# A change to a kernel

A Trainium2 kernel in Tile for eight cores. Each change is traced through the code before it is run; then its result is given, and at the end why.

## The inputs

From the reference program:

~~~python
kernel_name = 'mk_macaron_d1_jaxref_r8_287038'
~~~

The reference program's inputs, by name, type and shape, before any split over the cores:

~~~text
L0_attn_x: bfloat16 [4, 512, 128]
L0_attn_w_qkv: bfloat16 [384, 128]
L0_attn_w_o: bfloat16 [128, 128]
L0_ffn_Wqkv: bfloat16 [6, 128, 3072]
L0_ffn_q_scale: bfloat16 [6, 64]
L0_ffn_k_scale: bfloat16 [6, 64]
L0_ffn_Wo: bfloat16 [6, 1024, 128]
L0_ffn_ln_g: bfloat16 [6, 128]
L0_ffn_ln_b: bfloat16 [6, 128]
L0_ffn_W1: bfloat16 [6, 128, 682]
L0_ffn_b1: bfloat16 [6, 682]
L0_ffn_W2: bfloat16 [6, 341, 128]
L0_ffn_b2: bfloat16 [6, 128]
~~~

## The kernel

This version passes the check below. Parts that the changes do not touch are left out, as marked.

~~~python
import numpy as np
import ml_dtypes
from concourse import bass, mybir
from concourse.libnrt import (
    PhysicalAddress,
    get_dma_mask_from_physical,
    logical_to_physical_core_id,
)
F32 = mybir.dt.float32
BF = mybir.dt.bfloat16
ACT = mybir.ActivationFunctionType
ALU = mybir.AluOpType
AX = mybir.AxisListType
ET = mybir.EngineType
NB = ml_dtypes.bfloat16
DEPTH, HEADS, DH, W = 6, 16, 64, 32
DIN = 341
def input_shard_spec():
    return {}
def _tables():
# ... lines 21 to 31 stand in the diff
    for b in (0, 64):
        for d in range(32):
            R[b + d + 32, b + d] = -1.0
            R[b + d, b + d + 32] = 1.0
    c["rot"] = R.astype(NB)
    c["eye"] = np.eye(128, dtype=np.float32).astype(NB)
    c["cen"] = (np.eye(128) - 1.0 / 128).astype(NB)
    c["avg"] = np.full((128, 128), 1.0 / 128, np.float32).astype(NB)
    ind = np.zeros((128, 2, 32), np.float32)
    indT = np.zeros((128, 8, 128), np.float32)
    for j in range(8):
        for hp in range(2):
# ... lines 44 to 57 left out
    c["mask"] = m.reshape(128, 512).astype(NB)
    c["mask8"] = np.stack([(m0 if r % 2 == 0 else m).reshape(128, 512) for r in range(8)]).astype(NB)
    par = np.zeros((8, 128, 9), np.float32)
    for r in range(8):
        par[r, :, 0] = r % 2
        par[r, :, 1 + r] = 1.0
# ... lines 64 to 70 stand in the diff
class Plan:
    def __init__(self):
        self.ops = []
# ... lines 74 to 77 left out
    def op(self, eng, dur, fn, r=(), w=(), tab=None, t0=0.0, lag=0.0, after=(), bias=0.0):
        o = Op()
        o.i, o.eng, o.dur, o.fn, o.tab, o.t0, o.lag, o.bias = len(self.ops), eng, dur, fn, tab, t0, lag, bias
        deps = {a.i for a in after if a is not None}
        o.banks_new, o.banks_use = [], []
        for k in r:
            if k in self.lastw:
                deps.add(self.lastw[k])
        for k in w:
            if k in self.lastw:
                deps.add(self.lastw[k])
            deps.update(self.readers.get(k, ()))
        for k in r:
            self.readers.setdefault(k, set()).add(o.i)
        for k in w:
            self.lastw[k] = o.i
            self.readers[k] = set()
        for k in {*r, *w}:
            if k[0] == "#":
                if k not in self.bank_refs:
                    self.bank_refs[k] = 0
                    o.banks_new.append(k)
                self.bank_refs[k] += 1
                o.banks_use.append(k)
        deps.discard(o.i)
        o.deps = deps
        self.ops.append(o)
        return o
    def schedule(self):
        ops = self.ops
        succ = [[] for _ in ops]
        for o in ops:
            for d in o.deps:
                succ[d].append(o.i)
# ... lines 112 to 118 stand in the diff
        free = {e: 0.0 for e in ready}
        bank_free = [0.0] * NBANK
        bank_pool = list(range(NBANK))
        refs = dict(self.bank_refs)
        rel = {}
        tab = None
        left = len(ops)
        order = []
        avail = [o.t0 for o in ops]
        while left:
# ... lines 129 to 150 left out
            if o.tab:
                o.lag = o.lag
                if o.tab != tab:
                    tab = o.tab
# ... lines 155 to 184 left out
def kernel(tc, ins, outs):
    nc = tc.nc
    out = outs[0]
    V, A, G, T = nc.vector, nc.scalar, nc.gpsimd, nc.tensor
    pid = nc.partition_id()
    tabs = {k: nc.inline_tensor(v, name=f"tab_{k}") for k, v in _tables().items()}
    xflat = ins["L0_attn_x"].rearrange("b s d -> (b s) d")
# ... lines 192 to 194 left out
    ):
        def const(name, shape, dt=BF):
            return cp.tile(shape, dt, name=name)
        scratch = {}
        def tmp(name, shape, dt=BF):
            if name not in scratch:
                scratch[name] = cp.tile(shape, dt, name=name)
            return scratch[name]
        banks = [pp.tile([128, 512], F32, name=f"bank{i}") for i in range(NBANK)]
        pl = Plan()
        op = pl.op
# ... lines 206 to 215 stand in the diff
            C[k] = const("c_" + k, [128, n])
            eng.dma_start(out=C[k][:], in_=tabs[k][:, :])
        for k, n in (("eye", 128), ("avg", 128), ("rot", 128)):
            table(nc.scalar, k, n)
        Wq, Wo, W1, W2, Rq, Dq, Rk, Dk, W1g = ([None] * DEPTH for _ in range(9))
        w1i, w2i, wqi, woi = ins["L0_ffn_W1"], ins["L0_ffn_W2"], ins["L0_ffn_Wqkv"], ins["L0_ffn_Wo"]
        for l in range(DEPTH):
            Wq[l] = const(f"wq{l}", [128, 3072])
# ... lines 224 to 230 stand in the diff
            for nm, arr in (("rq", Rq), ("dq", Dq), ("rk", Rk), ("dk", Dk)):
                arr[l] = const(f"{nm}{l}", [128, 128])
# ... lines 233 to 239 stand in the diff
        ind = C["ind"][:].rearrange("p (j h) -> p j h", j=2)
        indT = C["indT"][:].rearrange("p (j h) -> p j h", j=8)
        qsc = const("qsc", [128, DEPTH])
        ksc = const("ksc", [128, DEPTH])
        qsf = const("qsf", [128, DEPTH], F32)
        ksf = const("ksf", [128, DEPTH], F32)
        gb = const("gb", [128, DEPTH])
        bb = const("bb", [128, DEPTH])
        gf = const("gf", [128, DEPTH], F32)
        with nc.allow_non_contiguous_dma(reason="small vectors"):
            for hp in range(2):
                nc.gpsimd.dma_start(out=qsc[64 * hp : 64 * hp + 64, :], in_=ins["L0_ffn_q_scale"].rearrange("l d -> d l"))
# ... lines 252 to 263 stand in the diff
            nc.sync.dma_start(out=W1[l][:, 384:725], in_=w1i[l, :, 341:682])
            nc.sync.dma_start(out=W2[l][:, 0:2, :], in_=w2i[l, 0:256, :].rearrange("(j p) d -> p j d", p=128))
            nc.sync.dma_start(out=W2[l][0:85, 2, :], in_=w2i[l, 256:341, :])
            if l < DEPTH - 1:
                nc.sync.dma_start(out=Wq[l + 1][:], in_=wqi[l + 1])
        wmv = const("wmv", [128, 128])
        wmo = const("wmo", [128, 128])
        nc.sync.dma_start(out=wmv[:], in_=ins["L0_attn_w_qkv"][256:384, :])
        nc.sync.dma_start(out=wmo[:], in_=ins["L0_attn_w_o"][:, :])
        ln16 = const("ln16", [128, 1], F32)
        epst = const("epst", [128, 1], F32)
# ... lines 275 to 299 stand in the diff
            V.memset(GT[t][:, :, 0:1], 0.0)
            V.memset(GT[t][:, :, 129:130], 0.0)
            V.memset(VN[t][:, :, 64:65], 1.0)
            V.memset(VS[t][:, :, 64:65], 1.0)
        esum = const("esum", [128, 8], F32)
        every = const("every", [128, 8, 256])
# ... lines 306 to 309 left out
        op(DVE, 70, lambda: V.tensor_copy(gf[:], gb[:]), w=["gf"])
        def prep(l):
            t0 = 0.0 if l == 0 else 16000.0 * l - 8000.0
            for nm, arr, sc_, src in (("rq", Rq, qsf, "rot"), ("dq", Dq, qsf, "eye"), ("rk", Rk, ksf, "rot"), ("dk", Dk, ksf, "eye")):
                def f(arr=arr, sc_=sc_, src=src):
                    if l == 0:
                        V.tensor_scalar(arr[l][:], C[src][:], sc_[:, l : l + 1], None, ALU.mult)
                    else:
                        G.tensor_scalar(arr[l][:], C[src][:], sc_[:, l : l + 1], None, ALU.mult)
# ... lines 319 to 340 stand in the diff
            op(ACTE, 320, lambda: A.activation(lnsq[:, n0:], lnxc[:, n0:], ACT.Square), r=["lnxc"], w=["lnsq"])
            op(PE, 130, lambda: T.matmul(B(f"#lv{u}")[:, 0:n], C["avg"][:], lnsq[:, n0:], start=True, stop=True), r=["lnsq"], w=[f"#lv{u}"])
# ... lines 343 to 359 stand in the diff
                even, odd = (logical_to_physical_core_id(lo + k, arm.node_id_4) for k in range(2))
                return rank, odd, get_dma_mask_from_physical(even, odd)
# ... lines 362 to 468 stand in the diff
                        sv = [B(s)[:].rearrange("p (e j a) -> p e j a", e=2, j=8) for s in S]
                        for hp in range(2):
                            T.matmul(B(S[hp])[:], C["eye"][:], mk[:], start=True, stop=False)
                        for j in range(8):
# ... lines 473 to 480 stand in the diff
                    O = tmp(f"O{t}", [128, 16, 64])
                    rd = tmp(f"rd{t}", [128, 16], F32)
                    parts = ((0, 6), (6, 6), (12, 4))
                    AVb = [f"#av{b}.{u}" for b in range(3)]
                    tps = f"#tp.{u}"
                    def avv(b):
                        n = parts[b][1]
                        return B(AVb[b])[:, 0 : n * 65].rearrange("p (h d) -> p h d", h=n)
                    def f_av():
                        for ph in range(2):
                            for b, (h0, n) in enumerate(parts):
                                for dh in range(n):
                                    h = h0 + dh
                                    for w in ((0, 1) if ph == 0 else (2, 3)):
# ... lines 495 to 501 stand in the diff
                        def f_tp(b=b, h0=h0, n=n):
                            tp = B(tps)[:].bitcast(BF)
                            for j in range(h0 // 2, (h0 + n) // 2):
                                T.transpose(tp[:, 128 * j : 128 * j + 128], O[:, 2 * j : 2 * j + 2, :].rearrange("p h d -> p (h d)"), C["eye"][:])
                        op(PE, n // 2 * 56, f_tp, r=[f"O{t}{b}"], w=[tps])
                    for b, (j0, nj) in enumerate(((0, 6), (6, 2))):
                        op(ACTE, (nj * 128 + 62) / 1.2, lambda j0=j0, nj=nj: A.activation(OT[t][:, j0 : j0 + nj, 1:129], B(tps)[:].bitcast(BF)[:, 128 * j0 : 128 * (j0 + nj)].rearrange("p (j a) -> p j a", j=nj), ACT.Copy), r=[tps], w=[f"OT{t}{b}"])
                    po = f"#po.{u}"
                    def f_wo():
                        for j in range(8):
                            T.matmul(B(po)[0:64, 0:129], Wo[l][:, j, 0:64], OT[t][:, j, 1:130], start=(j == 0), stop=(j == 7))
                            T.matmul(B(po)[64:128, 0:129], Wo[l][:, j, 64:128], OT[t][:, j, 0:129], start=(j == 0), stop=(j == 7))
                    op(PE, 8 * 57, f_wo, r=[f"OT{t}0", f"OT{t}1"], w=[po])
# ... lines 515 to 521 stand in the diff
                    mr = ["xsM.0"] if t == 0 else ["xsM.1", "xsM.b"]
                    s2, rl, xn = tmp(f"s2{t}", [128, 128]), tmp(f"rl{t}", [128, 128], F32), tmp(f"xn{t}", [128, 128])
                    pc, pv = f"#pc.{u}", f"#pvar.{u}"
                    pg, pa = f"#pg.{u}", f"#pa.{u}"
                    op(PE, 56, lambda: T.matmul(B(pc)[:, 0:128], C["cen"][:], xsM[:, c0 : c0 + 128], start=True, stop=True), r=mr, w=[pc])
                    op(ACTE, 158, lambda: A.activation(s2[:], B(pc)[:, 0:128], ACT.Square), r=[pc], w=[f"s2{t}"])
                    op(PE, 56, lambda: T.matmul(B(pv)[:, 0:128], C["avg"][:], s2[:], start=True, stop=True), r=[f"s2{t}"], w=[pv])
                    op(ACTE, 250, lambda: A.activation(rl[:], B(pv)[:, 0:128], ACT.Ln, bias=epst[:]), r=[pv], w=[f"rl{t}"], tab="E")
                    op(ACTE, 200, lambda: A.activation(rl[:], rl[:], ACT.Exp, scale=-0.5), r=[f"rl{t}"], w=[f"rl{t}"], tab="E")
                    op(DVE, 203, lambda: V.tensor_tensor(xn[:], B(pc)[:, 0:128], rl[:], ALU.mult), r=[pc, f"rl{t}"], w=[f"xn{t}"])
# ... lines 532 to 537 left out
                if part == 2:
                    pg, pa = f"#pg.{u}", f"#pa.{u}"
                    ge = tmp(f"ge{t}", [128, 384])
                    op(ACTE, 375, lambda: A.activation(ge[:], B(pg)[:, 0:384], ACT.Gelu), r=[pg], w=[f"ge{t}"], tab="G", after=[gel[(1, i, "#pg")]])
                    op(DVE, 469, lambda: V.tensor_tensor(GT[t][:, :, 1:129], B(pa)[:, 0:384].rearrange("p (m a) -> p m a", m=3), ge[:].rearrange("p (m a) -> p m a", m=3), ALU.mult), r=[pa, f"ge{t}"], w=[f"GT{t}"])
                    py = f"#py.{u}"
                    def f_w2():
                        T.matmul(B(py)[0:64, 0:129], b2[:, l, 0:64], ones[:, 1:130], start=True, stop=False)
                        T.matmul(B(py)[64:128, 0:129], b2[:, l, 64:128], ones[:, 0:129], start=True, stop=False)
                        for m in range(3):
                            T.matmul(B(py)[0:64, 0:129], W2[l][:, m, 0:64], GT[t][:, m, 1:130], start=False, stop=(m == 2))
# ... lines 549 to 558 stand in the diff
                        tile_layer(0, i, part)
                        tile_layer(1, i, part)
# ... lines 561 to 578 stand in the diff
            op(PE, 60, f_wo_t, w=["#woT"], t0=60000)
            op(DVE, 200, lambda: V.tensor_copy(woT[:], B("#woT")[:].bitcast(BF)[:, 0:128]), r=["#woT"], w=["woT"])
            op(PE, 60, lambda: T.matmul(B("#MT")[:, 0:128], wmv[:], woT[:], start=True, stop=True), r=["woT"], w=["#MT"])
            op(DVE, 200, lambda: V.tensor_copy(MT[:], B("#MT")[:, 0:128]), r=["#MT"], w=["MT"])
            def f_gather():
                inc = cc.remote_dma_broadcast_einops(esum[:], part_[:], remote_sem=s_sum, repeat="R p f -> S p (R f)")
                cc.wait_inc(s_sum, inc, acquire=[esum[:]])
            op(POOL, 300, f_gather, r=["part"], w=["esum"], lag=2500)
            op(DVE, 70, lambda: V.tensor_tensor(es2[:], esum[:], par[:, 1:9], ALU.mult), r=["esum"], w=["es2"])
            op(DVE, 70, lambda: V.reduce_sum(ssum[:], es2[:], axis=AX.X), r=["es2"], w=["ssum"])
# ... lines 589 to 596 stand in the diff
            fin, mine = tmp("fin", [128, 256]), tmp("mine", [128, 256])
            unshift(fin, 0, "fin")
            def f_ft():
                for t in range(2):
                    T.transpose(B("#fT")[:].bitcast(BF)[:, 128 * t : 128 * t + 128], fin[:, 128 * t : 128 * t + 128], C["eye"][:])
            op(PE, 120, f_ft, r=["fin"], w=["#fT"])
            op(DVE, 340, lambda: V.tensor_copy(mine[:], B("#fT")[:].bitcast(BF)[:, 0:256]), r=["#fT"], w=["mine"])
            def f_out():
                inc = cc.remote_dma_broadcast_einops(every[:], mine[:], remote_sem=s_out, repeat="R p f -> S p R f")
                cc.wait_inc(s_out, inc, acquire=[every[:]])
# ... lines 607 to 613 stand in the diff
                        A.preload_act_table_set("natural_log_exp_and_others" if cur == "E" else "gelu_and_others")
                    o.fn()
        oflat = out.rearrange("b s d -> (b s) d")
        for q, eng in enumerate((nc.sync, nc.scalar, nc.gpsimd, nc.sync)):
            eng.dma_start(out=oflat[512 * q : 512 * q + 512, :].rearrange("(r t p) d -> p r t d", p=128, t=2),
                          in_=every[:, 2 * q : 2 * q + 2, :].rearrange("p r (t d) -> p r t d", t=2))
~~~

## The check

Each version is built for the chip and then run in the instruction-level simulator with its race detector on. The run must end, and the outputs must be finite and agree with the reference within bounds. A version can fail by a data race, a semaphore race, a deadlock, NaN or inf, wrong values, a read of memory that it has not written, or a refusal by the build. The simulator fills memory that was never written with NaN and refuses most reads of bytes that still belong to an earlier tile. Tile gives a tile its slot at its first write; tiles of one tag take their slots in the order in which the code first writes them, while other ready work may be reordered; a deadlock over slots is found when the kernel is built. The race detector takes semaphore waits and drains, with what follows from them, as order. Queue order serves between TensorE's matmuls and transposes, except in the row-tile case below; on another engine it does not order a compute instruction's write after an earlier compute instruction's read, whatever the distance. It also counts as data races, when nothing orders them, two engines on one PSUM bank and 32-partition quadrant, reads included; two matmuls from different row tiles of one tiling mode into one bank and quadrant; and two Pool instructions in which different Q7 cores both read or both write the same 16 partitions, the cores being counted from each operand's start partition. A wait on an engine's compute instruction covers its earlier compute instructions. Most reads of SBUF or PSUM bytes last written under another tensor's name are refused, padding included.

## Change 1, to the kernel above

~~~diff
--- before.py
+++ after.py
@@ -21,11 +21,11 @@
     c = {}
     half = np.arange(0, DH, 2, dtype=np.float64)
     inv = 1.0 / 10000.0 ** (half / DH)
-    t = np.arange(-W, 256, dtype=np.float64)
+    t = np.arange(512, dtype=np.float64)
     fr = np.concatenate([inv, inv])[:, None] * t[None, :]
     base = (half + 0.4 * DH) / (1.4 * DH)
-    sc = np.concatenate([base, base])[:, None] ** ((t - 112) / (W // 2))[None, :]
-    d2 = lambda a: np.concatenate([a, a], 0).astype(NB)
+    sc = np.concatenate([base, base])[:, None] ** ((t - 256) / (W // 2))[None, :]
+    d2 = lambda a: np.concatenate([a, a], 0).reshape(128, 2, 256).transpose(1, 0, 2).astype(NB)
     c["qc"], c["qs"] = d2(np.cos(fr) * sc), d2(np.sin(fr) * sc)
     c["kc"], c["ks"] = d2(np.cos(fr) / sc), d2(np.sin(fr) / sc)
     R = np.zeros((128, 128), np.float32)
@@ -64,7 +64,8 @@
         par[r, :, 1 + (r ^ 1)] = 1.0
     c["par8"] = par
     return c
-PE, ACTE, DVE, POOL = ET.PE, ET.Activation, ET.DVE, ET.Pool
+PE, ACTE, DVE, POOL, SPE = ET.PE, ET.Activation, ET.DVE, ET.Pool, ET.SP
+COL = 0.53
 NBANK = 8
 class Op:
     __slots__ = ("i", "eng", "dur", "fn", "deps", "tab", "t0", "banks_new", "banks_use", "lag", "prio", "start", "end", "bias", "nsucc")
@@ -112,7 +113,7 @@
         for o in reversed(ops):
             o.prio = o.dur + o.bias + max([ops[k].prio + self.hop(o, ops[k]) for k in succ[o.i]], default=0.0)
         ndep = [len(o.deps) for o in ops]
-        ready = {e: [] for e in (PE, ACTE, DVE, POOL)}
+        ready = {e: [] for e in (PE, ACTE, DVE, POOL, SPE)}
         for o in ops:
             if not ndep[o.i]:
                 ready[o.eng].append(o.i)
@@ -206,10 +207,10 @@
         def B(key):
             return banks[pl.slot[key]]
         xtok = const("xtok", [128, 2, 128])
-        xhal = const("xhal", [33, 128])
+        xhal = const("xhal", [1, 128])
         par = const("par", [128, 9], F32)
         nc.sync.dma_start(out=xtok[:], in_=xflat[bass.ds(pid * 256, 256), :].rearrange("(t p) d -> p t d", p=128))
-        nc.sync.dma_start(out=xhal[:], in_=xflat[bass.ds((pid // 2) * 512 + 223, 33), :])
+        nc.sync.dma_start(out=xhal[:], in_=xflat[bass.ds((pid // 2) * 512 + 255, 1), :])
         nc.sync.dma_start(out=par[:], in_=tabs["par8"][bass.ds(pid, 1), :, :].rearrange("o p f -> (o p) f"))
         C = {}
         def table(eng, k, n):
@@ -224,7 +225,7 @@
             Wo[l] = const(f"wo{l}", [128, 8, 128])
             W1[l] = const(f"w1_{l}", [128, 768])
             W2[l] = const(f"w2_{l}", [128, 3, 128])
-            W1g[l] = const(f"w1g{l}", [128, 768])
+            W1g[l] = W1[l]
             G.memset(W1[l][:, 341:384], 0.0)
             G.memset(W1[l][:, 725:768], 0.0)
             G.memset(W2[l][:, 2, :], 0.0)
@@ -233,7 +234,10 @@
         nc.sync.dma_start(out=Wq[0][:, 0:1024], in_=wqi[0, :, 0:1024])
         nc.sync.dma_start(out=Wq[0][:, 1024:2048], in_=wqi[0, :, 1024:2048])
         nc.sync.dma_start(out=Wq[0][:, 2048:3072], in_=wqi[0, :, 2048:3072])
-        for k, n in (("qc", 288), ("qs", 288), ("kc", 288), ("ks", 288), ("ind", 64), ("indT", 1024), ("mask", 512), ("cen", 128)):
+        for k in ("qc", "qs", "kc", "ks"):
+            C[k] = const("c_" + k, [128, 256])
+            nc.scalar.dma_start(out=C[k][:], in_=tabs[k][bass.ds(pid % 2, 1), :, :].rearrange("o p f -> (o p) f"))
+        for k, n in (("ind", 64), ("indT", 1024), ("mask", 512), ("cen", 128)):
             table(nc.scalar, k, n)
         mask0 = const("mask0", [128, 512])
         nc.sync.dma_start(out=mask0[:], in_=tabs["mask8"][bass.ds(pid, 1), :, :].rearrange("o p f -> (o p) f"))
@@ -252,12 +256,13 @@
                 nc.gpsimd.dma_start(out=ksc[64 * hp : 64 * hp + 64, :], in_=ins["L0_ffn_k_scale"].rearrange("l d -> d l"))
             nc.sync.dma_start(out=gb[:], in_=ins["L0_ffn_ln_g"].rearrange("l d -> d l"))
             nc.sync.dma_start(out=bb[:], in_=ins["L0_ffn_ln_b"].rearrange("l d -> d l"))
-        b1 = const("b1", [1, DEPTH, 768])
-        b2 = const("b2", [1, DEPTH, 128])
-        G.memset(b1[:], 0.0)
-        nc.sync.dma_start(out=b1[:, :, 0:341], in_=ins["L0_ffn_b1"][:, 0:341].unsqueeze(0))
-        nc.sync.dma_start(out=b1[:, :, 384:725], in_=ins["L0_ffn_b1"][:, 341:682].unsqueeze(0))
-        nc.sync.dma_start(out=b2[:], in_=ins["L0_ffn_b2"][:, :].unsqueeze(0))
+        brow = const("brow", [128, DEPTH, 768])
+        G.memset(brow[:], 0.0)
+        b2 = const("b2", [128, DEPTH, 128])
+        G.memset(b2[:], 0.0)
+        nc.sync.dma_start(out=brow[0:1, :, 0:341], in_=ins["L0_ffn_b1"][:, 0:341].unsqueeze(0))
+        nc.sync.dma_start(out=brow[0:1, :, 384:725], in_=ins["L0_ffn_b1"][:, 341:682].unsqueeze(0))
+        nc.sync.dma_start(out=b2[0:1], in_=ins["L0_ffn_b2"][:, :].unsqueeze(0))
         for l in range(DEPTH):
             nc.sync.dma_start(out=Wo[l][:], in_=woi[l].rearrange("(j p) d -> p j d", p=128))
             nc.sync.dma_start(out=W1[l][:, 0:341], in_=w1i[l, :, 0:341])
@@ -275,25 +280,29 @@
         V.memset(ln16[:], 8.0 * float(np.log(2.0)))
         V.memset(epst[:], 1e-5)
         hs = const("hs", [128, 257], F32)
-        xsA = const("xsA", [128, 289])
+        xsA = const("xsA", [128, 257])
         xsM = const("xsM", [128, 257])
-        xr = const("xr", [128, 289], F32)
+        xr = const("xr", [128, 257], F32)
         OT = [const(f"OT{t}", [128, 8, 130]) for t in range(2)]
         GT = [const(f"GT{t}", [128, 3, 130]) for t in range(2)]
         VN = [const(f"VN{t}", [128, 16, 65]) for t in range(2)]
         VS = [const(f"VS{t}", [128, 16, 65]) for t in range(2)]
-        ones = const("ones", [1, 130])
-        brow = const("brow", [1, DEPTH, 768])
+        ones = const("ones", [128, 130])
         V.memset(ones[:, 1:129], 1.0)
         V.memset(ones[:, 0:1], 0.0)
         V.memset(ones[:, 129:130], 0.0)
         V.memset(hs[:, 0:1], 0.0)
         V.memset(hs[:, 256:257], 0.0)
-        V.memset(xsA[:, 288:289], 0.0)
-        hin = [const(f"hin{i}", [128, 33]) for i in range(11)]
+        V.memset(xsA[:, 256:257], 0.0)
+        hin = [const(f"hin{i}", [128, 1]) for i in range(11)]
+        hK = [const(f"hK{i}", [128, 256]) for i in range(12)]
+        hVt = const("hV", [128, 3, 1040])
+        hV = [hVt[32 * (i % 4) : 32 * (i % 4) + 32, i // 4, :] for i in range(12)]
         hmid = [const(f"hmid{i}", [128, 1]) for i in range(12)]
         for h in hin + hmid:
             V.memset(h[:], 0.0)
+        for h in hK + [hVt]:
+            G.memset(h[:], 0.0)
         for t in range(2):
             V.memset(OT[t][:, :, 0:1], 0.0)
             V.memset(OT[t][:, :, 129:130], 0.0)
@@ -319,22 +328,22 @@
                 op(DVE if l == 0 else POOL, 150 if l == 0 else 400, f, r=["qsf", "ksf"], w=[f"{nm}{l}"], t0=t0 / 2)
             for hf in range(2):
                 bk = f"#bias{l}{hf}"
-                op(PE, 160, lambda hf=hf, bk=bk: T.matmul(B(bk)[0:1, 0:384], bb[:, l : l + 1], W1[l][:, 384 * hf : 384 * hf + 384], start=True, stop=True), w=[bk], t0=t0 + 8000)
-                op(DVE, 460, lambda hf=hf, bk=bk: V.tensor_tensor(brow[:, l, 384 * hf : 384 * hf + 384], B(bk)[0:1, 0:384], b1[:, l, 384 * hf : 384 * hf + 384], ALU.add), r=[bk], w=[f"brow{l}"])
-            op(DVE, 260, lambda: V.tensor_scalar(W1g[l][:], W1[l][:], gf[:, l : l + 1], None, ALU.mult), r=["gf"], w=[f"w1g{l}"], t0=t0 + 8000)
+                op(PE, 200, lambda hf=hf, bk=bk: T.matmul(B(bk)[0:1, 0:384], bb[:, l : l + 1], W1[l][:, 384 * hf : 384 * hf + 384], start=True, stop=True), r=[f"w1raw{l}"], w=[bk], t0=t0 + 8000)
+                op(DVE, 460, lambda hf=hf, bk=bk: V.tensor_tensor(brow[0:1, l, 384 * hf : 384 * hf + 384], B(bk)[0:1, 0:384], brow[0:1, l, 384 * hf : 384 * hf + 384], ALU.add), r=[bk], w=[f"brow{l}"])
+            op(DVE, 260, lambda: V.tensor_scalar(W1g[l][:], W1[l][:], gf[:, l : l + 1], None, ALU.mult), r=["gf"], w=[f"w1g{l}", f"w1raw{l}"], t0=t0 + 8000)
         def xin():
             ps = B("#xT")[:].bitcast(BF)
             for t in range(2):
                 T.transpose(ps[:, 64 + 128 * t : 192 + 128 * t], xtok[:, t, :], C["eye"][:])
-            T.transpose(ps[:, 0:33], xhal[:], C["eye"][0:33, 0:33])
+            T.transpose(ps[:, 0:1], xhal[:], C["eye"][0:1, 0:1])
         op(PE, 200, xin, w=["#xT"])
-        op(DVE, 340, lambda: V.tensor_copy(xr[:, 33:289], B("#xT")[:].bitcast(BF)[:, 64:320]), r=["#xT"], w=["xr"])
-        op(DVE, 100, lambda: V.tensor_scalar(xr[:, 0:33], B("#xT")[:].bitcast(BF)[:, 0:33], par[:, 0:1], None, ALU.mult), r=["#xT"], w=["xr", "xrh"])
+        op(DVE, 340, lambda: V.tensor_copy(xr[:, 1:257], B("#xT")[:].bitcast(BF)[:, 64:320]), r=["#xT"], w=["xr"])
+        op(DVE, 100, lambda: V.tensor_scalar(xr[:, 0:1], B("#xT")[:].bitcast(BF)[:, 0:1], par[:, 0:1], None, ALU.mult), r=["#xT"], w=["xr", "xrh"])
         prep(0)
-        lnxb, lnxc, lnsq, lnr = (tmp(n, [128, 289], d) for n, d in (("lnxb", BF), ("lnxc", F32), ("lnsq", BF), ("lnr", F32)))
+        lnxb, lnxc, lnsq, lnr = (tmp(n, [128, 257], d) for n, d in (("lnxb", BF), ("lnxc", F32), ("lnsq", BF), ("lnr", F32)))
         def boundary_ln(u, own_only=False):
-            n0 = 33 if own_only else 0
-            n = 289 - n0
+            n0 = 1 if own_only else 0
+            n = 257 - n0
             op(DVE, 220, lambda: V.tensor_copy(lnxb[:, n0:], xr[:, n0:]), r=["xr", "xrh"], w=["lnxb"])
             op(PE, 130, lambda: T.matmul(B(f"#lm{u}")[:, 0:n], C["avg"][:], lnxb[:, n0:], start=True, stop=True), r=["lnxb"], w=[f"#lm{u}"])
             op(DVE, 370, lambda: V.tensor_tensor(lnxc[:, n0:], xr[:, n0:], B(f"#lm{u}")[:, 0:n], ALU.subtract), r=["xr", "xrh", f"#lm{u}"], w=["lnxc"])
@@ -343,17 +352,17 @@
             op(ACTE, 400, lambda: A.activation(lnr[:, n0:], B(f"#lv{u}")[:, 0:n], ACT.Ln, bias=epst[:]), r=[f"#lv{u}"], w=["lnr"], tab="E")
             op(ACTE, 320, lambda: A.activation(lnr[:, n0:], lnr[:, n0:], ACT.Exp, scale=-0.5), r=["lnr"], w=["lnr"], tab="E")
         HS = ["hs.0", "hs.1", "hs.b"]
-        XA = ["xsA.h", "xsA.0", "xsA.1", "xsA.b"]
+        XA = ["xsA.0", "xsA.1", "xsA.b"]
         def boundary_write():
             xc, lr = lnxc, lnr
-            op(DVE, 260, lambda: V.tensor_tensor(xsA[0:64, 0:288], xc[0:64, 1:289], lr[0:64, 1:289], ALU.mult), r=["lnxc", "lnr"], w=XA)
-            op(DVE, 260, lambda: V.tensor_tensor(xsA[64:128, 0:289], xc[64:128, 0:289], lr[64:128, 0:289], ALU.mult), r=["lnxc", "lnr"], w=XA)
-            op(POOL, 500, lambda: G.tensor_tensor(hs[0:64, 0:256], xc[0:64, 33:289], lr[0:64, 33:289], ALU.mult), r=["lnxc", "lnr"], w=HS)
-            op(POOL, 500, lambda: G.tensor_tensor(hs[64:128, 1:257], xc[64:128, 33:289], lr[64:128, 33:289], ALU.mult), r=["lnxc", "lnr"], w=HS)
+            op(DVE, 260, lambda: V.tensor_tensor(xsA[0:64, 0:256], xc[0:64, 1:257], lr[0:64, 1:257], ALU.mult), r=["lnxc", "lnr"], w=XA)
+            op(DVE, 260, lambda: V.tensor_tensor(xsA[64:128, 0:257], xc[64:128, 0:257], lr[64:128, 0:257], ALU.mult), r=["lnxc", "lnr"], w=XA)
+            op(POOL, 500, lambda: G.tensor_tensor(hs[0:64, 0:256], xc[0:64, 1:257], lr[0:64, 1:257], ALU.mult), r=["lnxc", "lnr"], w=HS)
+            op(POOL, 500, lambda: G.tensor_tensor(hs[64:128, 1:257], xc[64:128, 1:257], lr[64:128, 1:257], ALU.mult), r=["lnxc", "lnr"], w=HS)
         groups = [list(range(8))]
-        shared = [h[:] for h in hin + hmid] + [esum[:], every[:]]
-        with tc.collective(replica_groups=groups, shared_outs=shared, sems=25) as cc:
-            s_tail, s_mid, (s_sum, s_out) = cc.sems[0:11], cc.sems[11:23], cc.sems[23:25]
+        shared = [h[:] for h in hin + hmid + hK + [hVt]] + [esum[:], every[:]]
+        with tc.collective(replica_groups=groups, shared_outs=shared, sems=37) as cc:
+            s_tail, s_mid, (s_sum, s_out), s_kv = cc.sems[0:11], cc.sems[11:23], cc.sems[23:25], cc.sems[25:37]
             def link(arm):
                 rank = arm.logical % 8
                 lo = arm.logical - arm.logical % 2
@@ -362,107 +371,87 @@
             for arm in tc.SwitchCoreId([ET.Pool], n=128):
                 rank, odd, mask = link(arm)
                 if rank % 2:
-                    for dst, sem in [(h[:], s) for h, s in zip(hin, s_tail)] + [(h[64:128, :], s) for h, s in zip(hmid, s_mid)]:
-                        cc.wait_inc(sem, bin(mask).count("1"), acquire=[dst])
-            def p2p(dst, src, sem):
+                    n = bin(mask).count("1")
+                    for i in range(12):
+                        cc.wait_inc(s_kv[i], 2 * n, acquire=[hK[i][:], hV[i]])
+                        cc.wait_inc(s_mid[i], n, acquire=[hmid[i][64:128, :]])
+                        if i < 11:
+                            cc.wait_inc(s_tail[i], n, acquire=[hin[i][:] if i == 5 else hin[i][64:128, :]])
+            def p2p(sem, *moves):
                 for arm in tc.SwitchCoreId([ET.Pool], n=128):
                     rank, odd, mask = link(arm)
                     if rank % 2 == 0:
                         pa = PhysicalAddress.from_phys(odd, node_id=arm.node_id_4)
-                        cc.remote_dma(dst, src, remote_sem=sem, pid=pa.pnc, routing_id=pa.rid, dma_engine_mask=mask)
+                        for dst, src in moves:
+                            cc.remote_dma(dst, src, remote_sem=sem, pid=pa.pnc, routing_id=pa.rid, dma_engine_mask=mask)
             gel = {}
             def tile_layer(t, i, part):
                 l = i % DEPTH
                 c0 = 128 * t
-                kl = 0 if t == 0 else 32
-                nk = 160 - kl
                 u = f"{t}.{i}"
-                kT, qT = tmp(f"kT{t}", [128, 8, 160]), tmp(f"qT{t}", [128, 8, 128])
-                tl = f"t{t}"
-                xsr = ["xsA.h", "xsA.0"] if t == 0 else ["xsA.1", "xsA.b"]
+                kT = tmp("kT", [128, 288, 8])
+                qT = tmp(f"qT{t}", [128, 8, 128])
+                xk = ["xsA.0"] if t == 0 else ["xsA.1", "xsA.b"]
+                xs = xsA[:, c0 : c0 + 128]
                 if part == 0:
                     if t == 0 and i not in (0, 6):
-                        op(DVE, 70, lambda: V.tensor_copy(xsA[:, 0:32], hin[i - 1][:, 0:32]), w=["xsA.h"])
-                        op(DVE, 60, lambda: V.tensor_copy(xsA[64:128, 32:33], hin[i - 1][64:128, 32:33]), w=["xsA.0"])
-                    jobs = [("q", [0, 1, 2, 3]), ("q", [4, 5, 6, 7])]
-                    jobs += [("k", [0, 1, 2]), ("k", [3, 4, 5]), ("k", [6, 7])] if t == 0 else [("k", [0, 1, 2, 3]), ("k", [4, 5, 6, 7])]
+                        op(DVE, 60, lambda: V.tensor_copy(xsA[64:128, 0:1], hin[i - 1][64:128, :]), w=["xsA.0"])
+                    jobs = [("q", 0), ("k", 0), ("q", 4), ("k", 4)]
+                    tb = slice(c0, c0 + 128)
+                    v3 = lambda ap: ap[:].rearrange("p (a b) -> p a b", a=4)
+                    rr = tmp(f"rr{t}", [128, 256])
+                    ncl = tmp(f"ncl{t}", [128, 256], F32)
                     n2 = f"#n2.{u}"
-                    nmm = {"q": 0, "k": 0}
-                    cnt = {}
-                    for g, (kind, prs) in enumerate(jobs):
-                        n = len(prs)
-                        w = 128 if kind == "q" else nk
-                        N = n * w
-                        xs = xsA[:, 32 + c0 : 160 + c0] if kind == "q" else xsA[:, c0 + kl : c0 + 160]
-                        tb = slice(32 + c0, 160 + c0) if kind == "q" else slice(c0 + kl, c0 + 160)
-                        off = 0 if kind == "q" else 1024
-                        col = 0 if kind == "q" else 128
+                    for g, (kind, j0) in enumerate(jobs):
+                        off = (0 if kind == "q" else 1024) + 128 * j0
                         qb, sq, m1, m2, zb = (tmp(f"{nm}{t}{g}", [128, 512]) for nm in ("qb", "sq", "m1", "m2", "zb"))
-                        pq, zp, rb = f"#pq{g}.{u}", f"#zp{g}.{u}", f"#rb{g}.{u}"
-                        def f_pq(prs=prs, w=w, xs=xs, off=off, pq=pq):
-                            for r, j in enumerate(prs):
-                                T.matmul(B(pq)[:, w * r : w * r + w], Wq[l][:, off + 128 * j : off + 128 * j + 128], xs, start=True, stop=True)
-                        op(PE, n * w / 2.35, f_pq, r=xsr, w=[pq])
-                        op(ACTE, (N + 62) / 1.2, lambda qb=qb, pq=pq, N=N: A.activation(qb[:, 0:N], B(pq)[:, 0:N], ACT.Copy), r=[pq], w=[f"qb{t}{g}"])
-                        op(POOL, N * 2.08 + 30, lambda sq=sq, qb=qb, N=N: G.tensor_tensor(sq[:, 0:N], qb[:, 0:N], qb[:, 0:N], ALU.mult), r=[f"qb{t}{g}"], w=[f"sq{t}{g}"])
-                        v3 = lambda ap, n=n, N=N: ap[:, 0:N].rearrange("p (a b) -> p a b", a=n)
-                        for mm, tbn in ((m1, "c"), (m2, "s")):
-                            nm = f"m{'1' if tbn == 'c' else '2'}{t}{g}"
-                            op(DVE, N / 1.92 + 70, lambda mm=mm, qb=qb, v3=v3, tb=tb, n=n, w=w, key=kind + tbn: V.tensor_tensor(v3(mm), v3(qb), C[key][:, tb].unsqueeze(1).to_broadcast([128, n, w]), ALU.mult), r=[f"qb{t}{g}"], w=[nm])
-                        def f_z(kind=kind, N=N, m1=m1, m2=m2, zp=zp):
+                        pq, zp = f"#pq{g}.{u}", f"#zp{g}.{u}"
+                        def f_pq(off=off, pq=pq):
+                            for r in range(4):
+                                T.matmul(B(pq)[:, 128 * r : 128 * r + 128], Wq[l][:, off + 128 * r : off + 128 * r + 128], xs, start=True, stop=True)
+                        op(PE, 512 * COL, f_pq, r=xk, w=[pq])
+                        op(ACTE, 478, lambda qb=qb, pq=pq: A.activation(qb[:], B(pq)[:], ACT.Copy), r=[pq], w=[f"qb{t}{g}"])
+                        op(POOL, 1107, lambda sq=sq, qb=qb: G.tensor_tensor(sq[:], qb[:], qb[:], ALU.mult), r=[f"qb{t}{g}"], w=[f"sq{t}{g}"])
+                        for mm, tbn, nm in ((m1, "c", "m1"), (m2, "s", "m2")):
+                            op(DVE, 336, lambda mm=mm, qb=qb, key=kind + tbn: V.tensor_tensor(v3(mm), v3(qb), C[key][:, tb].unsqueeze(1).to_broadcast([128, 4, 128]), ALU.mult), r=[f"qb{t}{g}"], w=[f"{nm}{t}{g}"])
+                        def f_z(kind=kind, m1=m1, m2=m2, zp=zp):
                             Dm, Rm = (Dq[l], Rq[l]) if kind == "q" else (Dk[l], Rk[l])
-                            T.matmul(B(zp)[:, 0:N], Dm[:], m1[:, 0:N], start=True, stop=False)
-                            T.matmul(B(zp)[:, 0:N], Rm[:], m2[:, 0:N], start=False, stop=True)
-                        op(PE, 2 * N / 2.37, f_z, r=[f"m1{t}{g}", f"m2{t}{g}", f"d{kind}{l}", f"r{kind}{l}"], w=[zp])
-                        op(ACTE, (N + 62) / 1.2, lambda zb=zb, zp=zp, N=N: A.activation(zb[:, 0:N], B(zp)[:, 0:N], ACT.Copy), r=[zp], w=[f"zb{t}{g}"])
-                    def f_n2(kind):
-                        col = 0 if kind == "q" else 128
-                        w = 128 if kind == "q" else nk
-                        where = {j: (g, r) for g, (kd, prs) in enumerate(jobs) if kd == kind for r, j in enumerate(prs)}
-                        for a in range(2):
+                            T.matmul(B(zp)[:], Dm[:], m1[:], start=True, stop=False)
+                            T.matmul(B(zp)[:], Rm[:], m2[:], start=False, stop=True)
+                        op(PE, 1024 * COL, f_z, r=[f"m1{t}{g}", f"m2{t}{g}", f"d{kind}{l}", f"r{kind}{l}"], w=[zp])
+                        op(ACTE, 478, lambda zb=zb, zp=zp: A.activation(zb[:], B(zp)[:], ACT.Copy), r=[zp], w=[f"zb{t}{g}"])
+                    def f_n2():
+                        for g, (kind, j0) in sorted(enumerate(jobs), key=lambda e: "qk".index(e[1][0])):
                             for q4 in range(4):
-                                j = 4 * a + q4
-                                g, r = where[j]
-                                T.matmul(B(n2)[32 * q4 : 32 * q4 + 32, col : col + w], ind[:, a, :], scratch[f"sq{t}{g}"][:, w * r : w * r + w], start=(a == 0), stop=(a == 1))
-                    rr = tmp(f"rr{t}", [128, 288])
-                    ncl = tmp(f"ncl{t}", [128, 288], F32)
-                    for kind in ("q", "k"):
-                        lo = 0 if kind == "q" else 128
-                        hi = lo + (128 if kind == "q" else nk)
-                        gs = [g for g, (kd, _) in enumerate(jobs) if kd == kind]
-                        n2 = f"#n2{kind}.{u}"
-                        op(PE, 130, lambda kind=kind, n2=n2, lo=lo: f_n2b(kind, n2, lo), r=[f"sq{t}{g}" for g in gs], w=[n2])
-                        def f_n2b(kind, n2, col):
-                            w = 128 if kind == "q" else nk
-                            where = {j: (g, r) for g, (kd, prs) in enumerate(jobs) if kd == kind for r, j in enumerate(prs)}
-                            for a in range(2):
-                                for q4 in range(4):
-                                    g, r = where[4 * a + q4]
-                                    T.matmul(B(n2)[32 * q4 : 32 * q4 + 32, 0:w], ind[:, a, :], scratch[f"sq{t}{g}"][:, w * r : w * r + w], start=(a == 0), stop=(a == 1))
-                        w = hi - lo
-                        op(DVE, 200, lambda n2=n2, lo=lo, hi=hi, w=w: V.tensor_scalar(ncl[:, lo:hi], B(n2)[:, 0:w], 1e-24, None, ALU.max), r=[n2], w=[f"ncl{t}{kind}"])
-                        op(ACTE, 200, lambda lo=lo, hi=hi: A.activation(ncl[:, lo:hi], ncl[:, lo:hi], ACT.Ln, scale=65536.0), r=[f"ncl{t}{kind}"], w=[f"ncl{t}{kind}"], tab="E")
-                        op(ACTE, 290, lambda lo=lo, hi=hi: A.activation(rr[:, lo:hi], ncl[:, lo:hi], ACT.Exp, scale=-0.5, bias=ln16[:]), r=[f"ncl{t}{kind}"], w=[f"rr{t}{kind}"], tab="E")
-                    for g, (kind, prs) in enumerate(jobs):
-                        n = len(prs)
-                        w = 128 if kind == "q" else nk
-                        N = n * w
+                                col = 0 if kind == "q" else 128
+                                T.matmul(B(n2)[32 * q4 : 32 * q4 + 32, col : col + 128], ind[:, j0 // 4, :], scratch[f"sq{t}{g}"][:, 128 * q4 : 128 * q4 + 128], start=(j0 == 0), stop=(j0 == 4))
+                    op(PE, 512 * COL + 200, f_n2, r=[f"sq{t}{g}" for g in range(4)], w=[n2])
+                    op(DVE, 333, lambda: V.tensor_scalar(ncl[:], B(n2)[:, 0:256], 1e-24, None, ALU.max), r=[n2], w=[f"ncl{t}"])
+                    op(ACTE, 305, lambda: A.activation(ncl[:], ncl[:], ACT.Ln, scale=65536.0), r=[f"ncl{t}"], w=[f"ncl{t}"], tab="E")
+                    op(ACTE, 398, lambda: A.activation(rr[:], ncl[:], ACT.Exp, scale=-0.5, bias=ln16[:]), r=[f"ncl{t}"], w=[f"rr{t}"], tab="E")
+                    for g, (kind, j0) in enumerate(jobs):
                         lo = 0 if kind == "q" else 128
                         rb = f"#rb{g}.{u}"
                         zb = scratch[f"zb{t}{g}"]
-                        def f_rb(prs=prs, w=w, lo=lo, rb=rb):
-                            for r, j in enumerate(prs):
-                                T.matmul(B(rb)[:, w * r : w * r + w], indT[:, j, :], rr[:, lo : lo + w], start=True, stop=True)
-                        op(PE, N / 2.35, f_rb, r=[f"rr{t}{kind}"], w=[rb])
-                        dst = qT[:, prs[0] : prs[0] + n, :] if kind == "q" else kT[:, prs[0] : prs[0] + n, kl:160]
-                        op(DVE, N / 0.96 + 66, lambda dst=dst, rb=rb, zb=zb, n=n, N=N: V.tensor_tensor(dst, B(rb)[:, 0:N].rearrange("p (a b) -> p a b", a=n), zb[:, 0:N].rearrange("p (a b) -> p a b", a=n), ALU.mult), r=[rb, f"zb{t}{g}"], w=[f"{kind}T{t}"])
-                    if t == 1:
-                        op(POOL, 340, lambda: G.tensor_copy(kT[:, :, 0:32], scratch["kT0"][:, :, 128:160]), r=["kT0"], w=["kT1h"])
-                    for nm, buf, cs, keys in (("VN", VN[t], 32 + c0, ["xsA.0"] if t == 0 else ["xsA.1", "xsA.b"]), ("VS", VS[t], c0, ["xsA.h", "xsA.0"] if t == 0 else ["xsA.0", "xsA.1", "xsA.b"])):
-                        for hf in range(2):
-                            pv = f"#pv{nm}{hf}.{u}"
-                            op(PE, 216, lambda pv=pv, cs=cs, hf=hf: T.matmul(B(pv)[:], xsA[:, cs : cs + 128], Wq[l][:, 2048 + 512 * hf : 2560 + 512 * hf], start=True, stop=True), r=keys, w=[pv])
-                            op(ACTE, 480, lambda buf=buf, hf=hf, pv=pv: A.activation(buf[:, 8 * hf : 8 * hf + 8, 0:64], B(pv)[:].rearrange("p (h d) -> p h d", h=8), ACT.Copy), r=[pv], w=[f"{nm}{t}"])
+                        def f_rb(j0=j0, lo=lo, rb=rb):
+                            for r in range(4):
+                                T.matmul(B(rb)[:, 128 * r : 128 * r + 128], indT[:, j0 + r, :], rr[:, lo : lo + 128], start=True, stop=True)
+                        op(PE, 512 * COL, f_rb, r=[f"rr{t}"], w=[rb])
+                        dst = qT[:, j0 : j0 + 4, :] if kind == "q" else kT[:, 32 + c0 : 160 + c0, j0 : j0 + 4].rearrange("p a j -> p j a")
+                        op(DVE, 602, lambda dst=dst, rb=rb, zb=zb: V.tensor_tensor(dst, v3(B(rb)), v3(zb), ALU.mult), r=[rb, f"zb{t}{g}"], w=[f"qT{t}" if kind == "q" else f"kT.{t}"] + (["kT.b"] if kind == "k" and t == 0 else []))
+                    if t == 0:
+                        op(POOL, 340, lambda: G.tensor_copy(kT[:, 0:32].rearrange("p a j -> p (a j)"), hK[i][:]), r=[f"rr{t}"], w=["kT.h"])
+                    for hf in range(2):
+                        pv = f"#pv{hf}.{u}"
+                        op(PE, 512 * COL, lambda pv=pv, hf=hf: T.matmul(B(pv)[:], xs, Wq[l][:, 2048 + 512 * hf : 2560 + 512 * hf], start=True, stop=True), r=xk, w=[pv])
+                        op(ACTE, 480, lambda hf=hf, pv=pv: A.activation(VN[t][:, 8 * hf : 8 * hf + 8, 0:64], B(pv)[:].rearrange("p (h d) -> p h d", h=8), ACT.Copy), r=[pv], w=[f"VN{t}"])
+                    fl = lambda ap: ap.rearrange("p h d -> p (h d)")
+                    op(SPE, 60, lambda: nc.sync.dma_start(out=fl(VS[t][32:128]), in_=fl(VN[t][0:96])), r=[f"VN{t}"], w=[f"VS{t}"], lag=2200)
+                    if t == 0:
+                        op(SPE, 60, lambda: nc.sync.dma_start(out=fl(VS[0][0:32]), in_=hV[i]), r=["VN0"], w=["VS0h"], lag=2200)
+                    else:
+                        op(SPE, 60, lambda: nc.sync.dma_start(out=fl(VS[1][0:32]), in_=fl(VN[0][96:128])), r=["VN0"], w=["VS1h"], lag=2200)
+                        op(POOL, 150, lambda: p2p(s_kv[i], (hK[i][:], kT[:, 256:288].rearrange("p a j -> p (a j)")), (hV[i], fl(VN[1][96:128]))), r=["kT.1", "VN1"])
                     S = [f"#S{hp}.{u}" for hp in range(2)]
                     mk = mask0 if t == 0 else C["mask"]
                     def f_s():
@@ -473,8 +462,8 @@
                             for w in range(4):
                                 for hp in range(2):
                                     r0, k0 = 64 * hp, 64 * (w // 2)
-                                    T.matmul(sv[hp][k0 : k0 + 64, w % 2, j, :], kT[r0 : r0 + 64, j, 32 * w : 32 * w + 64], qT[r0 : r0 + 64, j, 32 * w : 32 * w + 32], start=False, stop=(j == 7 and w % 2 == 1))
-                    op(PE, 1300, f_s, r=[f"qT{t}", f"kT{t}"] + (["kT1h"] if t == 1 else []), w=S)
+                                    T.matmul(sv[hp][k0 : k0 + 64, w % 2, j, :], kT[r0 : r0 + 64, c0 + 32 * w : c0 + 32 * w + 64, j], qT[r0 : r0 + 64, j, 32 * w : 32 * w + 32], start=False, stop=(j == 7 and w % 2 == 1))
+                    op(PE, 1300, f_s, r=[f"qT{t}"] + (["kT.h", "kT.0"] if t == 0 else ["kT.b", "kT.1"]), w=S)
                     P = [tmp(f"P{t}{hp}", [128, 2, 8, 32]) for hp in range(2)]
                     for hp in range(2):
                         op(ACTE, 478, lambda hp=hp: A.activation(P[hp][:], B(S[hp])[:].rearrange("p (e j a) -> p e j a", e=2, j=8), ACT.Exp, scale=8.0), r=[S[hp]], w=[f"P{t}{hp}"], tab="E")
@@ -495,7 +484,7 @@
                                         k0 = 64 * (w // 2)
                                         buf = VS[t] if w % 2 == 0 else VN[t]
                                         T.matmul(avv(b)[32 * w : 32 * w + 32, dh, :], P[h % 2][k0 : k0 + 64, w % 2, h // 2, :], buf[k0 : k0 + 64, h, :], start=True, stop=True)
-                    op(PE, 1000, f_av, r=[f"P{t}0", f"P{t}1", f"VN{t}", f"VS{t}"], w=AVb)
+                    op(PE, 1000, f_av, r=[f"P{t}0", f"P{t}1", f"VN{t}", f"VS{t}", f"VS{t}h"], w=AVb)
                     for b, (h0, n) in enumerate(parts):
                         op(DVE, 110, lambda b=b, h0=h0, n=n: V.reciprocal(rd[:, h0 : h0 + n], avv(b)[:, :, 64]), r=[AVb[b]], w=[f"rd{t}{b}"])
                         op(DVE, n * 64 / 0.96 + 66, lambda b=b, h0=h0, n=n: V.tensor_tensor(O[:, h0 : h0 + n, :], avv(b)[:, :, 0:64], rd[:, h0 : h0 + n].unsqueeze(2).to_broadcast([128, n, 64]), ALU.mult), r=[AVb[b], f"rd{t}{b}"], w=[f"O{t}{b}"])
@@ -515,7 +504,7 @@
                     op(DVE, 203, lambda: V.tensor_tensor(xsM[:, c0 : c0 + 129], hs[:, c0 : c0 + 129], B(po)[:, 0:129], ALU.add), r=[po, f"hs.{t}", "hs.b"], w=[f"xsM.{t}", "xsM.b"])
                     op(DVE, 203, lambda: V.tensor_tensor(hs[:, c0 : c0 + 129], hs[:, c0 : c0 + 129], B(po)[:, 0:129], ALU.add), r=[po], w=[f"hs.{t}", "hs.b"])
                     if t == 1:
-                        op(POOL, 150, lambda: p2p(hmid[i][64:128, :], xsM[64:128, 256:257], s_mid[i]), r=["xsM.1"], )
+                        op(POOL, 150, lambda: p2p(s_mid[i], (hmid[i][64:128, :], xsM[64:128, 256:257])), r=["xsM.1"], )
                 if part == 1:
                     if t == 0:
                         op(DVE, 60, lambda: V.tensor_copy(xsM[64:128, 0:1], hmid[i][64:128, :]), w=["xsM.0"])
@@ -549,10 +538,10 @@
                             T.matmul(B(py)[64:128, 0:129], W2[l][:, m, 64:128], GT[t][:, m, 0:129], start=False, stop=(m == 2))
                     op(PE, 4 * 57, f_w2, r=[f"GT{t}"], w=[py])
                     if i not in (5, 11):
-                        op(DVE, 203, lambda: V.tensor_tensor(xsA[:, 32 + c0 : 161 + c0], hs[:, c0 : c0 + 129], B(py)[:, 0:129], ALU.add), r=[py, f"hs.{t}", "hs.b"], w=[f"xsA.{t}", "xsA.b"])
+                        op(DVE, 203, lambda: V.tensor_tensor(xsA[:, c0 : c0 + 129], hs[:, c0 : c0 + 129], B(py)[:, 0:129], ALU.add), r=[py, f"hs.{t}", "hs.b"], w=[f"xsA.{t}", "xsA.b"])
                     op(DVE, 203, lambda: V.tensor_tensor(hs[:, c0 : c0 + 129], hs[:, c0 : c0 + 129], B(py)[:, 0:129], ALU.add), r=[py], w=[f"hs.{t}", "hs.b"])
                     if t == 1 and i not in (5, 11):
-                        op(POOL, 150, lambda: p2p(hin[i][:], xsA[:, 256:289], s_tail[i]), r=["xsA.1"], )
+                        op(POOL, 150, lambda: p2p(s_tail[i], (hin[i][64:128, :], xsA[64:128, 256:257])), r=["xsA.1"], )
             def block(i0):
                 for i in range(i0, i0 + 6):
                     for part in range(3):
@@ -561,18 +550,18 @@
                     if i < 5:
                         prep(i + 1)
             def unshift(dst, lo, key):
-                op(DVE, 340, lambda: V.scalar_tensor_tensor(dst[0:64, lo : lo + 256], hs[0:64, 0:256], 0.5, xr[0:64, 33:289], ALU.mult, ALU.add), r=HS + ["xr"], w=[key])
-                op(DVE, 340, lambda: V.scalar_tensor_tensor(dst[64:128, lo : lo + 256], hs[64:128, 1:257], 0.5, xr[64:128, 33:289], ALU.mult, ALU.add), r=HS + ["xr"], w=[key])
+                op(DVE, 340, lambda: V.scalar_tensor_tensor(dst[0:64, lo : lo + 256], hs[0:64, 0:256], 0.5, xr[0:64, 1:257], ALU.mult, ALU.add), r=HS + ["xr"], w=[key])
+                op(DVE, 340, lambda: V.scalar_tensor_tensor(dst[64:128, lo : lo + 256], hs[64:128, 1:257], 0.5, xr[64:128, 1:257], ALU.mult, ALU.add), r=HS + ["xr"], w=[key])
             boundary_ln("a")
             boundary_write()
             block(0)
-            unshift(xr, 33, "xr")
-            tail = tmp("tail5", [128, 33])
-            op(DVE, 80, lambda: V.tensor_copy(tail[:], xr[:, 256:289]), r=["xr"], w=["tail5"])
-            op(POOL, 150, lambda: p2p(hin[5][:], tail[:], s_tail[5]), r=["tail5"], )
+            unshift(xr, 1, "xr")
+            tail = tmp("tail5", [128, 1])
+            op(DVE, 80, lambda: V.tensor_copy(tail[:], xr[:, 256:257]), r=["xr"], w=["tail5"])
+            op(POOL, 150, lambda: p2p(s_tail[5], (hin[5][:], tail[:])), r=["tail5"], )
             boundary_ln("b", own_only=True)
             ln1, part_, es2, ssum, ssb, ov = (tmp(n, [128, k], d) for n, k, d in (("ln1", 256, F32), ("part", 1, F32), ("es2", 8, F32), ("ssum", 1, F32), ("ssb", 1, BF), ("ov", 1, F32)))
-            op(DVE, 330, lambda: V.tensor_tensor(ln1[:], lnxc[:, 33:289], lnr[:, 33:289], ALU.mult), r=["lnxc", "lnr"], w=["ln1"])
+            op(DVE, 330, lambda: V.tensor_tensor(ln1[:], lnxc[:, 1:257], lnr[:, 1:257], ALU.mult), r=["lnxc", "lnr"], w=["ln1"])
             op(DVE, 330, lambda: V.reduce_sum(part_[:], ln1[:], axis=AX.X), r=["ln1"], w=["part"])
             def f_wo_t():
                 T.transpose(B("#woT")[:].bitcast(BF)[:, 0:128], wmo[:], C["eye"][:])
@@ -589,8 +578,8 @@
             op(DVE, 70, lambda: V.tensor_copy(ssb[:], ssum[:]), r=["ssum"], w=["ssb"])
             op(PE, 60, lambda: T.matmul(B("#mo")[:, 0:1], MT[:], ssb[:], start=True, stop=True), r=["ssb", "MT"], w=["#mo"])
             op(DVE, 70, lambda: V.tensor_copy(ov[:], B("#mo")[:, 0:1]), r=["#mo"], w=["ov"])
-            op(DVE, 200, lambda: V.tensor_scalar(xr[:, 33:289], xr[:, 33:289], ov[:, 0:1], None, ALU.add), r=["ov"], w=["xr"])
-            op(DVE, 80, lambda: V.tensor_scalar(xr[:, 0:33], hin[5][:], ov[:, 0:1], par[:, 0:1], ALU.add, ALU.mult), r=["ov"], w=["xrh"])
+            op(DVE, 200, lambda: V.tensor_scalar(xr[:, 1:257], xr[:, 1:257], ov[:, 0:1], None, ALU.add), r=["ov"], w=["xr"])
+            op(DVE, 80, lambda: V.tensor_scalar(xr[:, 0:1], hin[5][:], ov[:, 0:1], par[:, 0:1], ALU.add, ALU.mult), r=["ov"], w=["xrh"])
             boundary_ln("c")
             boundary_write()
             block(6)
@@ -607,7 +596,7 @@
             op(POOL, 300, f_out, r=["mine"], w=["every"])
             order = pl.schedule()
             cur = None
-            with tc.manual_schedule(engines={PE, ACTE, DVE, POOL}):
+            with tc.manual_schedule(engines={PE, ACTE, DVE, POOL, SPE}):
                 for o in order:
                     if o.tab and o.tab != cur:
                         cur = o.tab
~~~

### Trace

**Step 1. The hunks in order.**
- `_tables`: positions 0..511, scale centred at 256; qc/qs/kc/ks become [2,128,256].
- Engine SPE is added to the planner's `ready`.
- `xhal` is [1,128], token 255 only.
- `W1g[l] = W1[l]`: the scaled copy goes in place.
- Rope tables load by `pid % 2` on the scalar queue.
- `b1` folds into `brow` [128,6,768]; `b2` and `ones` get 128 partitions.
- `xsA`, `xr`, `ln*` lose 32 columns; `hin` is [128,1]; new shared `hK`, `hVt`.
- 37 collective semaphores; `p2p` takes several moves; waits are regrouped.
- Part 0 is rewritten: shared `kT` [128,288,8], one `n2` bank, `VS` by DMA on SP, K/V halo sent.
- Index shifts in the residual code; SPE in `manual_schedule`.

**Step 2. Tables.** `a` is [64,512], doubled to [128,512], then `.reshape(128, 2, 256).transpose(1, 0, 2)` gives index 0 = positions 0..255 and 1 = 256..511. A core loads half `pid % 2`. An odd core's halo keys were rotated on the even core at 224..255 and its queries at 256 up: consistent. Is the larger exponent harmful? (t-256)/16 runs from -16 to 15.9; the smallest base is 25.6/89.6 = 0.286, so the scale reaches about 5e8 and its inverse 2e-9. Both fit bf16, and `R` pairs rows d and d+32, which share a base. In a score the scales of q and k leave base^((tq-tk)/16), as with the old centre. Norms come from unscaled `qb`. No precision is lost.

**Step 3. In-place W1.** Could the bias matmul see scaled weights? It has `r=[f"w1raw{l}"]`, and the scaling op writes `w1raw{l}`, so `deps.update(self.readers.get(k, ()))` puts scaling after both halves. `prep` is called for 0 and, under `if i < 5`, for 1..5: each layer is scaled once. Input and output patterns coincide exactly, so the two-port overlap hazard of a shifted copy does not arise.

**Step 4. Biases.** `brow` is zeroed on all rows and row 0 gets b1 by DMA; the add reads and writes `brow[0:1, ...]`. With K=128 rows 1..127 contribute 0 times 1. `b2` is zeroed whole, then row 0 loaded; `ones` is set on every partition, its edge columns 0. The pg/pa matmuls are left out; with `[:]` style slices both operands grow together, as `f_w2` shows for `b2` and `ones`.

**Step 5. Input and boundary shifts.** `xin` writes column 0 from `xhal` with `eye[0:1, 0:1]`. A lone 2-byte transpose element also zeroes its partner half-word, by the Trainium skill's PSUM page; that is column 1, and readers use 0 and 64..319. `xr[:, 1:257]` takes the 256 own tokens. `xsA[0:64, 0:256]` = x[1:257] and `xsA[64:128, 0:257]` = x[0:257]: the shift by one that the old code had at offset 32. Column 256 is zeroed in the lower half and written above. `hs` uses [1:257] likewise. On even cores `par[:, 0:1]` = 0 clears the halo.

**Step 6. The projections and n2.** Jobs are q0, k0, q4, k4. `sorted` is stable and runs g = 0, 2, 1, 3. In quadrant q4 that is: q start into columns 0..127, q stop; then k start into 128..255, k stop. The k start clears the bank's bits, which would matter only for an open q group; q has already finished, and its data stay. `ind[:, j0 // 4, :]` picks 0 and 1 as the old `a` did. `ncl` [128,256] reads four written quadrants. `f_rb` binds `j0`, `lo`, `rb`; later reuse of the name `j0` for `OT` cannot reach it, and `f_n2` has its own loop variables.

**Step 7. kT.** Tile 0 writes columns 32..159, tile 1 160..287, the halo copy 0..31. `f_s` for t=0, w=3 reads 96..159; for t=1, w=0 it reads 128..191, the first half from tile 0. Keys: t=0 needs `kT.h`, `kT.0`; t=1 needs `kT.b`, `kT.1`, and t=0's k jobs write `kT.b`. Next layer's t=0 writes wait for both `f_s`. The destination has steps 1 and 8 elements within a partition, the stationary operand a step of 8: later dims stay in the partition row. All bytes are written before the first read.

**Step 8. VS.** `VS[t][32:128]` takes `VN[t][0:96]`, `VS[1][0:32]` takes `VN[0][96:128]`, `VS[0][0:32]` takes `hV[i]`. Row p is thus token p-32, as before. Window 2 reads rows 64..127, tokens 32..95, matching kT columns 64..127. The rows carry the ones column, set in `VN` by `V.memset`. On even cores `hV` is all zero, ones column included; does the denominator vanish? Query windows also hold own keys, and `mask0` suppresses the halo, so it does not. `f_av` lists `VS{t}` and `VS{t}h`.

**Step 9. Remote traffic.** The even core sends kT[:, 256:288], tokens 224..255, and VN[1][96:128] to `hK[i]` and `hV[i]` on one semaphore. The receiver waits for `2 * n`, the total, so no partial arrival passes. `hV[i]` for i = 0, 4, 8 share partitions 0..31 in columns 0, 1, 2; i = 11 is partitions 96..127, column 2: disjoint bytes. `hin[i][64:128, :]` is acquired where only that half is read; i=5 is whole, as `p2p(s_tail[5], (hin[5][:], tail[:]))` sends it. Semaphores: 11+12+2+12 = 37. Memsets of `hK` and `hVt` stand before the collective, like those of `hin`, and both are in `shared`.

**Step 10. Can it deadlock?** If the early `wait_inc` blocked Pool in order, the passing code would have held odd Pool at tail 10 before its own layer 0; so those waits bind at readers. New readers are Pool (`kT.h`) and SP (`VS0h`). The odd core waits on even's layer i; even's layers 0..5 need no data from odd. Even needs odd at `f_gather`, whose `part` follows layer 5, while `p2p(s_kv[5])` is ready from `kT.1` and `VN1` much earlier. The picking rule is left out, but nothing printed draws a cycle.

**Step 11. Order of reuse and space.** Next-layer writes of `kT.1` and `VN1` follow the p2p reader in the plan, and the sources are ordinary tiles, as `xsM` and `xsA` are in the old sends. Pool's new copy starts at partition 0 on both operands, so each core keeps its own 16. Space falls: `b1` 9,216 and six `W1g` 9,216 bytes go, against 6,144 for `hK` and 6,240 for `hVt`.

**Step 12. Weighing.** No printed line gives a wrong index or an unordered access. The riskiest new access is the odd core's read of `hV[i]` by SP, closed by `cc.wait_inc(s_kv[i], 2 * n, acquire=[hK[i][:], hV[i]])`. What remains is builder behaviour: `pid % 2` on the scalar queue, the transposed inline array, and deferred waits on SP and Pool. The forecast is a pass.

Verdict before the run: it passes the check (chance of passing: 73 in 100).

### Result

The version passed the check.

## Why change 1 passed

A near version produced NaN or inf:

~~~text
concourse.bass_interp.WorkerFailure: Worker process crashed during simulation: 4 (exit code 1), 8 (exit code 1)
Worker 4 raised bass_rust.NonfiniteError: dt.float32@bank2_109_set:[[512, 128], [1, 512]]_acted has 2119 nonfinite elements, 3.23333740234375%
(The other workers' errors are in this exception's `raised`, and on stderr.)
~~~

From that version to this one (the hunks that bear on the fault; 3 others are left out):

~~~diff
--- before.py
+++ after.py
@@ -22,9 +22,9 @@
     half = np.arange(0, DH, 2, dtype=np.float64)
     inv = 1.0 / 10000.0 ** (half / DH)
-    t = np.arange(-W, 256, dtype=np.float64)
+    t = np.arange(512, dtype=np.float64)
     fr = np.concatenate([inv, inv])[:, None] * t[None, :]
     base = (half + 0.4 * DH) / (1.4 * DH)
-    sc = np.concatenate([base, base])[:, None] ** ((t - 112) / (W // 2))[None, :]
-    d2 = lambda a: np.concatenate([a, a], 0).astype(NB)
+    sc = np.concatenate([base, base])[:, None] ** ((t - 256) / (W // 2))[None, :]
+    d2 = lambda a: np.concatenate([a, a], 0).reshape(128, 2, 256).transpose(1, 0, 2).astype(NB)
     c["qc"], c["qs"] = d2(np.cos(fr) * sc), d2(np.sin(fr) * sc)
     c["kc"], c["ks"] = d2(np.cos(fr) / sc), d2(np.sin(fr) / sc)
@@ -235,5 +235,8 @@
         nc.sync.dma_start(out=Wq[0][:, 1024:2048], in_=wqi[0, :, 1024:2048])
         nc.sync.dma_start(out=Wq[0][:, 2048:3072], in_=wqi[0, :, 2048:3072])
-        for k, n in (("qc", 288), ("qs", 288), ("kc", 288), ("ks", 288), ("ind", 64), ("indT", 1024), ("mask", 512), ("cen", 128)):
+        for k in ("qc", "qs", "kc", "ks"):
+            C[k] = const("c_" + k, [128, 256])
+            nc.scalar.dma_start(out=C[k][:], in_=tabs[k][bass.ds(pid % 2, 1), :, :].rearrange("o p f -> (o p) f"))
+        for k, n in (("ind", 64), ("indT", 1024), ("mask", 512), ("cen", 128)):
             table(nc.scalar, k, n)
         mask0 = const("mask0", [128, 512])
@@ -395,5 +398,5 @@
                         op(DVE, 60, lambda: V.tensor_copy(xsA[64:128, 0:1], hin[i - 1][64:128, :]), w=["xsA.0"])
                     jobs = [("q", 0), ("k", 0), ("q", 4), ("k", 4)]
-                    tb = slice(32 + c0, 160 + c0)
+                    tb = slice(c0, c0 + 128)
                     v3 = lambda ap: ap[:].rearrange("p (a b) -> p a b", a=4)
                     rr = tmp(f"rr{t}", [128, 256])
~~~

The likeliest place to break was the rotary position scale across cores. The odd core no longer recomputes its 32 halo keys; it copies them from `hK[i]`, already rotated and scaled by the even core. Queries carry `sc`, keys `1/sc`, so a score keeps base^((tq-tk)/16) only if both cores count positions on one axis. Here `t = np.arange(512...)` and `tabs[k][bass.ds(pid % 2, 1), :, :]` give the even core 0..255 and the odd core 256..511, so halo keys at 224..255 meet queries from 256.

The near version kept `np.arange(-W, 256...)` and `tb = slice(32 + c0, 160 + c0)`, so both cores used 0..255. Halo keys at 224..255 met queries from 0: 256 positions off, an extra base^-16, about 5e8 for the smallest base, 25.6/89.6. `ACT.Exp` with `scale=8.0` then overflows.

The message reports 2119 nonfinite elements after an activation over a [128, 512] bank; it names no instruction, so the score Exp is likely. In one such bank, halo keys of tile 0 fill at most 32 × 256 = 8192 elements, which 2119 fits. The older passing kernel was protected because each core rotated its own halo at -32..-1. The deciding rule comes from the code. Neither version was run on a chip.

The trace in hindsight. The forecast was right. Step 2 decided it: "rotated on the even core at 224..255 and its queries at 256 up: consistent" is exactly the property that the near version lacks, and its range and 5e8 recount correctly. Step 10 inferred from the passing code that the early waits bind at readers; the settled rule for `cc.wait_inc` confirms it. The result settles the doubts of step 12 in the simulator: `pid % 2` on the scalar queue, the transposed inline array, and the waits seen by SP and Pool. Step 8's "`mask0` suppresses the halo" and step 10's scheduling rest partly on left-out lines.

To carry over. When a change sends already rotated and scaled keys to another core instead of recomputing them there, check that both cores' position tables share one axis, by multiplying the query and key scales at the boundary.
